# A change to a kernel

A Trainium2 kernel in raw Bass. Each change is traced through the code before it is run; then its result is given, and at the end why.

## The inputs

From the reference program:

~~~python
kernel_name = 'mk_gnn_ffn_d2_gnn_r8_39edf8'
~~~

The reference program's inputs, by name, type and shape:

~~~text
x: float32 [6250, 256]
src: int32 [106250]
dst: int32 [106250]
edge_attr3_1x1: float32 [106250, 1, 1]
L0_gnn_W: float32 [256, 256]
L0_gnn_w_att_src: float32 [1, 4, 64]
L0_gnn_w_att_dst: float32 [1, 4, 64]
L0_ffn_gamma: float32 [256]
L0_ffn_beta: float32 [256]
L0_ffn_Wr: float32 [256, 8]
L0_ffn_br: float32 [8]
L0_ffn_W1: float32 [8, 256, 512]
L0_ffn_b1: float32 [8, 512]
L0_ffn_W2: float32 [8, 512, 256]
L0_ffn_b2: float32 [8, 256]
L1_gnn_W: float32 [256, 256]
L1_gnn_attn_l: float32 [8, 32]
L1_gnn_attn_r: float32 [8, 32]
L1_ffn_Wr: float32 [256, 8]
L1_ffn_br: float32 [8]
L1_ffn_W1: float32 [8, 256, 512]
L1_ffn_b1: float32 [8, 512]
L1_ffn_W2: float32 [8, 512, 256]
L1_ffn_b2: float32 [8, 256]
L1_ffn_gamma: float32 [256]
L1_ffn_beta: float32 [256]
~~~

## The kernel

This version passes the check below. Parts that the changes do not touch are left out, as marked.

~~~python
import concourse.bass as bass
from concourse import mybir
import math
from contextlib import ExitStack, contextmanager
F32 = mybir.dt.float32
BF16 = mybir.dt.bfloat16
F32R = mybir.dt.float32r
I32 = mybir.dt.int32
U32 = mybir.dt.uint32
ALU = mybir.AluOpType
ACT = mybir.ActivationFunctionType
AX = mybir.AxisListType
ENGINE = mybir.EngineType
N = 6250
D = 256
NE = 106250
P = 128
KD = D // P
# ... lines 19 to 22 left out
TB = 125
NB = -(-N // P)
# ... lines 25 to 27 left out
PADN = N + P
NSLOT = 4
AHEAD = 3
G = 104
GT = TILES // G
GTOK = 2 * TB
NG = N // GTOK
E = 8
HID = 512
KH = HID // P
# ... lines 38 to 41 left out
GROUP = 4
# ... lines 43 to 50 left out
ROWS_OF_TILE = 256
SUB = ROWS_OF_TILE // P
NT = (2 * N + E * (ROWS_OF_TILE - 1)) // ROWS_OF_TILE
MOST = -(-N // ROWS_OF_TILE)
REGION = (MOST + 1) * ROWS_OF_TILE
PASSES = ((0, 0), (0, 1), (1, 0))
HEADS = (4, 8)
SBUF_END = 229344
AT_NODES = 24704
AT_W1 = AT_NODES + 20480
AT_W2 = AT_W1 + 4 * E * KD * HID
AT_XP = AT_W2 + 4 * E * KH * D
# ... lines 63 to 81 left out
class Kernel:
# ... lines 83 to 86 left out
    def sem(self, name):
        if name not in self.sems:
            self.sems[name] = self.nc.alloc_semaphore(name=name)
        return self.sems[name]
    def sb(self, name, shape, dt=F32):
        return self.stack.enter_context(self.nc.sbuf_tensor(name, shape, dt))
    def at(self, name, offset, shape, dt=F32):
        return self.nc.alloc_sbuf_tensor_at(name, shape, dt, offset=self.arena + offset)
# ... lines 95 to 102 left out
    def phase(self):
        outer = self.stack
        with ExitStack() as self.stack:
            yield
        self.stack = outer
def emit(nc, a):
# ... lines 109 to 115 stand in the diff
        k.part = k.sb("part", [P, 1])
        k.ones = k.sb("ones", [P, 1])
        k.eps = k.sb("eps", [P, 1])
        k.seg = k.dram("seg_start_penalty", [TILES, P])
        k.segr = k.dram("seg_end_penalty", [TILES, P])
        k.reld = k.dram("rel_rows", [TILES, P], BF16)
# ... lines 122 to 130 left out
        k.yab = k.dram("yab", [1 + 2 * N + ROWS_OF_TILE, D])
# ... lines 132 to 140 left out
        with k.phase():
            k.arena = -(-(SBUF_END - k.nc.sbuf_bytes_remaining) // 32) * 32
            k.srcE = k.sb("srcE1", [P, TILES], I32)
            k.relE = k.sb("relE1", [P, TILES])
            k.n0 = k.sb("n0_1", [1, TILES], I32)
            k.single_row = k.sb("single_row1", [1, TILES])
            k.first_row = k.sb("first_row1", [1, TILES])
            with k.phase():
# ... lines 149 to 154 stand in the diff
                k.zero = k.sb("zero", [P, 1])
                k.blank = k.sb("blank", [P, SUB, D + 1])
                k.expert = k.sb("f0expert", [1, NT], I32)
                k.tile_row = k.sb("f0tile_row", [1, NT], I32)
                k.stage(middle)
# ... lines 160 to 165 left out
def view(words, at, *dims):
    names = "abcde"[:len(dims)]
    part = words[:, at:at + math.prod(dims)]
    return part.rearrange(f"p ({' '.join(names)}) -> p {' '.join(names)}", **dict(zip(names, dims)))
def rows_of(ap, row):
    return ap[bass.ds(row, ROWS), :].rearrange("(b p) d -> p b d", p=TB)
def row_groups(count, size=None):
    size = size or GROUP
    whole, tail = divmod(count, P)
    groups = [(i * P, min(size, whole - i), 0) for i in range(0, whole, size)]
# ... lines 176 to 183 left out
def begin(k):
    nc, a, H = k.nc, k.a, HEADS[0]
    x = a["x"]
    W = D + 2 * H
    S = lambda name: k.sem(f"begin_{name}")
# ... lines 189 to 193 left out
    k.edst = k.dram("edst0", [PADN, 3 * H], BF16)
    with k.phase():
# ... lines 196 to 219 left out
        psT = [k.ps[:, u, 0:KD * P].rearrange("p (h n) -> p h n", h=KD) for u in range(3)]
        psO = [k.ps[:, 3 + u, 0:W] for u in range(3)]
        psW = k.ps[:, 6, 0:512].rearrange("p (h n) -> p h n", h=KD)
        psA = k.ps[:, 7, 0:KD * 2 * H].rearrange("p (h n) -> p h n", h=KD)
        view = lambda ap: ap.rearrange("(g p) e -> p g e", p=G)
        loads = [(dT[:, :, :], view(a["dst_t"])), (prevT[:, :, :], view(a["dst_prev_t"])),
                 (nextT[:, :, :], view(a["dst_next_t"])), (dE[:, :], a["dst_e"]),
# ... lines 227 to 230 left out
        with nc.Block() as block:
            @block.sync
            def _(sp):
# ... lines 234 to 262 left out
                for g in range(NGRP):
# ... lines 264 to 267 left out
                    if g == NGRP - 5:
                        sp.wait_ge(S("step"), PREP)
                        sp.dma_start(view(k.seg), pen[:, :, :]).then_inc(S("kept"), 16)
                        sp.dma_start(view(k.segr), penr[:, :, :]).then_inc(S("kept"), 16)
                        sp.dma_start(view(k.reld), relT[:, :, :]).then_inc(S("kept"), 16)
# ... lines 273 to 286 left out
            def _(dve):
# ... lines 288 to 296 left out
                    dve.sem_inc(S("pause"), 1)
# ... lines 298 to 301 left out
                    dve.sem_inc(S("pause"), 1)
# ... lines 303 to 310 left out
                def rows(g):
                    u = g % XRING
                    dve.wait_ge(S("rstd"), g + 1)
                    dve.sem_inc(S("pause"), 1)
                    for b, n in blocks(g):
                        nc.vector.tensor_scalar(xb[0:n, u, b, :], xb[0:n, u, b, :], mv[0:n, u, b, 0:1], mv[0:n, u, b, 1:2],
                                                ALU.subtract, ALU.mult).then_inc(S("normed"), 1)
# ... lines 318 to 356 left out
            def _(pe):
# ... lines 358 to 368 left out
                def size(m):
# ... lines 370 to 378 left out
                    pe.sem_inc(S("pause"), 1)
# ... lines 380 to 387 left out
                    pe.sem_inc(S("pause"), 1)
# ... lines 389 to 398 left out
            def _(pool):
                nc.gpsimd.memset(k.acc[:, :, :], 0.0).then_inc(S("cleared"), 1)
                pool.wait_ge(S("zpad"), 1)
                pool.dma_start(k.edst[N:PADN, :], zpad[:, :]).then_inc(S("pad"), 16)
                for g, (row, full, tail) in enumerate(groups):
# ... lines 404 to 409 left out
                    pool.sem_inc(S("pause"), 1)
                    nc.gpsimd.tensor_copy(parts[0:n, u, 0:count, 0, :], value).then_inc(S("part0"), 1)
                    pool.wait_ge(S("part0"), g + 1)
                    nc.gpsimd.tensor_tensor(rest[0:n, u, 0:count, 0, :], value, parts[0:n, u, 0:count, 0, :], ALU.subtract).then_inc(S("rest0"), 1)
# ... lines 414 to 416 left out
                    nc.gpsimd.tensor_tensor(rest[0:n, u, 0:count, 1, :], rest[0:n, u, 0:count, 0, :], parts[0:n, u, 0:count, 1, :], ALU.subtract).then_inc(S("rest1"), 1)
# ... lines 418 to 420 left out
                pool.wait_ge(S("cleared"), 1)
            @block.scalar
            def _(act):
# ... lines 424 to 429 left out
                def size(m):
# ... lines 431 to 433 left out
                def turned(m):
# ... lines 435 to 438 left out
                    nc.scalar.copy(xt[:, m % 3, :, 0:n], psT[m % 3][:, :, 0:n]).then_inc(S("xt"), 1)
                def product(m):
# ... lines 441 to 445 left out
                    nc.scalar.copy(tb[0:n, u, b, :], psO[m % 3][0:n, :]).then_inc(S("row"), 1)
# ... lines 447 to 456 left out
def norm_stats(k, dve, tag, x, stats, mv, out, n):
    for b in range(x.shape[1]):
        last = k.nc.vector.bn_stats(stats[:, b, :], x[:, b, :])
    last.then_inc(k.sem(tag + "_stats"), 1)
def norm_var(k, dve, tag, x, stats, mv, out, n):
    dve.wait_ge(k.sem(tag + "_stats"), n)
    dve.sem_inc(k.sem(tag + "_pause"), 1)
    for b in range(x.shape[1]):
        last = k.nc.vector.bn_aggr(mv[:, b, :], stats[:, b, :])
    last.then_inc(k.sem(tag + "_var"), 1)
def norm_root(k, dve, tag, x, stats, mv, out, n):
    dve.wait_ge(k.sem(tag + "_root"), n)
    dve.sem_inc(k.sem(tag + "_pause"), 1)
    k.nc.vector.reciprocal(mv[:, :, 1:2], mv[:, :, 1:2]).then_inc(k.sem(tag + "_rstd"), 1)
def norm_rows(k, dve, tag, x, stats, mv, out, n, each=None, between=None):
    dve.wait_ge(k.sem(tag + "_rstd"), n)
    for b in range(x.shape[1]):
        last = k.nc.vector.tensor_scalar(out[:, b, :], x[:, b, :], mv[:, b, 0:1], mv[:, b, 1:2], ALU.subtract, ALU.mult)
# ... lines 475 to 484 left out
def root_step(k, tag, act, mv, n):
    act.wait_ge(k.sem(tag + "_var"), n)
    k.nc.scalar.activation(mv[:, :, 1:2], mv[:, :, 1:2], ACT.Sqrt, bias=k.eps[0:TB, :]).then_inc(k.sem(tag + "_root"), 1)
def table1(k):
    nc, a, H = k.nc, k.a, HEADS[1]
    W = D + 2 * H
    S = lambda name: k.sem(f"tab_{name}")
# ... lines 492 to 520 left out
    def rows_of_group(ap, g, at=0):
# ... lines 522 to 535 left out
    def first_x(sp):
        sp.wait_ge(k.sem("ex_up"), 2 * NT)
        for g in range(XRING):
            load_x(sp, g)
    def sync(sp):
# ... lines 541 to 553 left out
        sp.wait_ge(k.sem("ex_w1p"), NT)
# ... lines 555 to 570 left out
    def vector(dve):
        nc.vector.memset(zpad[:, :], 0.0).then_inc(S("zpad"), 1)
        def sums(g):
            u = g % XRING
            dve.wait_ge(S(f"x{u}"), 48 * (g // XRING + 1))
            dve.sem_inc(S("pause"), 1)
            for j in range(2):
# ... lines 578 to 580 left out
                last.then_inc(S("half" if j == 0 else "sum"), 1)
                dve.wait_ge(S("half" if j == 0 else "sum"), g + 1)
                dve.sem_inc(S("pause"), 1)
# ... lines 584 to 589 left out
            dve.sem_inc(S("pause"), 1)
# ... lines 591 to 593 left out
        def rows(g):
# ... lines 595 to 600 left out
            dve.sem_inc(S("pause"), 1)
            for b in range(count):
                nc.vector.tensor_scalar(xn[0:n, g % TRING, b, :], xb[0:n, u, b, :], mv[0:n, u, b, 0:1], mv[0:n, u, b, 1:2],
                                        ALU.subtract, ALU.mult).then_inc(S("normed"), 1)
# ... lines 605 to 620 left out
    def tensor(pe):
        pe.wait_ge(S("w"), 32)
        pe.wait_ge(k.sem("ex_evicted"), NT)
# ... lines 624 to 639 left out
            pe.sem_inc(S("pause"), 1)
# ... lines 641 to 649 left out
            pe.sem_inc(S("pause"), 1)
# ... lines 651 to 659 left out
    def gpsimd(pool):
        pool.wait_ge(S("zpad"), 1)
        pool.dma_start(k.edst[N:PADN, :], zpad[:, :]).then_inc(S("pad"), 16)
        for g in range(NGRP):
# ... lines 664 to 668 left out
            pool.sem_inc(S("pause"), 1)
            nc.gpsimd.tensor_copy(parts[0:n, u, 0:count, 0, :], value).then_inc(S("part0"), 1)
            pool.wait_ge(S("part0"), g + 1)
            nc.gpsimd.tensor_tensor(rest[0:n, u, 0:count, 0, :], value, parts[0:n, u, 0:count, 0, :], ALU.subtract).then_inc(S("rest0"), 1)
# ... lines 673 to 675 left out
            nc.gpsimd.tensor_tensor(rest[0:n, u, 0:count, 1, :], rest[0:n, u, 0:count, 0, :], parts[0:n, u, 0:count, 1, :], ALU.subtract).then_inc(S("rest1"), 1)
# ... lines 677 to 679 left out
    def scalar(act):
# ... lines 681 to 684 left out
        def turned(m):
# ... lines 686 to 690 left out
            nc.scalar.copy(xt[:, m % 3, :, 0:n], psT[m % 3][:, :, 0:n]).then_inc(S("xt"), 1)
        def product(m):
            g, b = block_of[m]
            n, u = sizes[g][b], g % TRING
            act.wait_ge(S("product"), m + 1)
            if b == 0 and g >= TRING:
                act.wait_ge(S(f"stored{u}"), 32 * (g // TRING))
            nc.scalar.copy(tb[0:n, u, b, :], psO[m % 3][0:n, :]).then_inc(S("row"), 1)
# ... lines 699 to 705 stand in the diff
            if b == 0 and g + 2 < NGRP:
                root(g + 2)
            turned(m)
            clear(m)
            if m:
# ... lines 711 to 713 left out
def edges(k, layer):
    nc, a, H = k.nc, k.a, HEADS[layer]
# ... lines 716 to 719 left out
    S = lambda name: k.sem(f"edge{layer}_{name}")
    with k.phase():
# ... lines 722 to 749 left out
        ps = k.ps
        psX, psR, psA, psF = ps[0:R, 4, 0:P], ps[:, 5, 0:R], ps[:, 6, 0:R], ps[:, 7, 0:3]
        psCol, psCol2 = ps[0:R, 4, 256:257], ps[0:R, 4, 258:259]
        psFwd, psBack = ps[0:1, 5, P:P + FLAT], ps[0:1, 5, 320:320 + FLAT]
        flat = lambda ap: ap.rearrange("o (h j) -> o h j", h=H)
        hj = lambda ap: ap.rearrange("p (h j) -> p h j", h=H)
        aggr = [ps[:, q, 0:3 * P].rearrange("p (s n) -> p s n", s=3) for q in range(NSLOT)]
        with nc.Block() as block:
            @block.gpsimd
            def _(pool):
                for c in range(CHUNKS):
# ... lines 761 to 764 left out
                    for j in range(CH):
                        row = k.srcE[:, c * CH + j:c * CH + j + 1].bitcast(U32)
                        nc.gpsimd.indirect_dma_start(
                            g[:, u, j, :], None, k.rows, bass.IndirectOffsetOnAxis(ap=row, axis=0),
# ... lines 769 to 772 left out
            def _(sp):
                def load(c, i, u, used=True):
                    _, at0 = nc.values_load_multi_w_load_instructions(
                        k.n0[0:1, bass.ds(c * CH, CH)], engines=[ENGINE.SP], min_val=0, max_val=N - 1,
                        skip_runtime_bounds_check_because="destinations are nodes, clamped at zero on the chip")
# ... lines 778 to 781 left out
                    sem = S(f"loaded{u}")
                    sp.dma_start(relrow[:, u, :].rearrange("p (o n) -> p o n", o=1),
                                 k.reld[bass.ds(rows, CH), :].rearrange("(o t) e -> o (t e)", o=1).rearrange("(z o) n -> z o n", z=1).to_broadcast([P, 1, CH * P])).then_inc(sem, 16)
                    for h in range(H):
                        sp.dma_start(pen[h * CH:(h + 1) * CH, u, :], k.seg[bass.ds(rows, CH), :]).then_inc(sem, 16)
                        sp.dma_start(penr[h * CH:(h + 1) * CH, u, :], k.segr[bass.ds(rows, CH), :]).then_inc(sem, 16)
                    for j in range(CH):
                        sp.dma_start(edw[:, u, j, :], k.edst[bass.ds(at0[j], P), :]).then_inc(sem, 16)
# ... lines 790 to 794 left out
            def act_scores(act, c, i, u):
                n = c + 1
                def first():
                    gathered(act, c, i, u)
                    act.wait_ge(S("zz0"), n)
                    nc.scalar.copy(hj(esrc[:, :]), g[:, u, :, D:W].rearrange("p j h -> p h j")).then_inc(S("esrc"), 1)
                def small():
                    nc.scalar.copy(relc[:, u, :], k.relE[:, bass.ds(c * CH, CH)]).then_inc(S("relc"), 1)
                    nc.scalar.copy(flat(cpen[:, 0:FLAT])[:, :, 1:CH + 1],
                                   k.single_row[0:1, bass.ds(c * CH, CH)].rearrange("o (z j) -> o z j", z=1).to_broadcast([1, H, CH])).then_inc(S("cpen"), 1)
                def expand():
                    act.wait_ge(S("expanded"), n * 4 + 4)
                    act.wait_ge(S("ce"), n * CE - (CE - 1))
                    nc.scalar.copy(hj(ad[:, :]), psA.rearrange("p (j h) -> p h j", h=H)).then_inc(S("ad"), 1)
                def exps():
                    act.wait_ge(S("diff"), n + 1)
                    nc.scalar.activation(wt[:, u, :], dd[:, :], ACT.Exp).then_inc(S("exp"), 1)
                def factor():
# ... lines 813 to 815 left out
                    nc.scalar.activation(frow[:, D:D + H], ce[:, 1, :], ACT.Exp).then_inc(S("frow"), 1)
# ... lines 817 to 821 left out
                    pe.sem_inc(S("pause"), 1)
# ... lines 823 to 856 left out
            def dve_scores(dve, c, i, u):
                n = c + 1
                scan = nc.vector.tensor_tensor_scan
                def one_hot():
                    loaded(dve, i, u)
                    dve.wait_ge(S("expanded"), n * 4)
                    dve.sem_inc(S("pause"), 1)
                    nc.vector.tensor_scalar(pt[:, :], relrow[:, u, :], k.part[:, :], None, ALU.is_equal).then_inc(S("pt"), 1)
# ... lines 865 to 905 left out
                def diff():
# ... lines 907 to 909 left out
                    nc.vector.tensor_tensor(dd[:, :], ll[:, 0, :], ll[:, 1, :], ALU.subtract).then_inc(S("diff"), 1)
# ... lines 911 to 946 left out
            def message_of(dve, c, u, j):
                nc.vector.tensor_tensor(msg[:, j % NSLOT, :].rearrange("p (h d) -> p h d", h=H), g[:, u, j, 0:D].rearrange("p (h d) -> p h d", h=H),
                                        weight(u, j).to_broadcast([P, H, DH]), ALU.mult).then_inc(S("msg_dve"), 1)
# ... lines 950 to 1013 left out
            def _(dve):
                for q in range(NSLOT):
                    nc.vector.memset(ps[:, q, :], 0.0).then_inc(S("added"), 1)
# ... lines 1017 to 1060 left out
def dispatch(k):
    nc, a, H = k.nc, k.a, HEADS[0]
    DH = D // H
    S = lambda name: k.sem(f"n0_{name}")
# ... lines 1065 to 1089 left out
    before = k.sb("n0before", [P, P], BF16)
# ... lines 1091 to 1102 left out
    ps = k.ps
    psX = [ps[:, q, 0:D + H] for q in range(4)]
    psY = [ps[:, 4 + q, 0:KD * P].rearrange("p (h n) -> p h n", h=KD) for q in range(2)]
# ... lines 1106 to 1113 left out
    def sync(sp):
# ... lines 1115 to 1131 left out
        for g in range(NGRP):
# ... lines 1133 to 1137 left out
            if 3 <= g < 3 + E:
                e = g - 3
                sp.dma_start(k.w1[:, e, :, :], a["L0_ffn_W1"][e].rearrange("(h p) n -> p h n", p=P)).then_inc(S("w"), 16)
                sp.dma_start(k.w2[:, e, :, :], a["L0_ffn_W2"][e].rearrange("(c p) n -> p c n", p=P)).then_inc(S("w"), 16)
# ... lines 1142 to 1151 left out
    def tensor(pe):
        def turn_in(g, b):
# ... lines 1154 to 1159 left out
            nc.tensor.transpose(psX[m % 4][0:n, D:D + H], k.acc[0:H, KD, row:row + n], k.ident[0:H, 0:H]).then_inc(S("turned_in"), 1)
# ... lines 1161 to 1165 left out
            pe.sem_inc(S("pause"), 1)
# ... lines 1167 to 1174 left out
            pe.sem_inc(S("pause"), 1)
# ... lines 1176 to 1198 left out
    def scalar(act):
# ... lines 1200 to 1208 left out
        def rows_again(g, b):
            uy, n, m, nb = g % Y0RING, sizes[g][b], first_block[g] + b, len(sizes[g])
            act.wait_ge(S("y"), m + 1)
            if b == 0:
                nc.scalar.copy(y[0:n, uy, 0:nb, :, D], dest[0:n, m:m + nb, :]).then_inc(S("dest"), 1)
            nc.scalar.copy(y[0:n, uy, b, 1, 0:D], y[0:n, uy, b, 0, 0:D]).then_inc(S("y_again"), 1)
# ... lines 1215 to 1223 left out
        def logit(g):
# ... lines 1225 to 1228 left out
            nc.scalar.copy(logits[0:n, g % 2, 0:nb, :], psL[g % 2][0:n, 0:nb, :]).then_inc(S("logit"), 1)
# ... lines 1230 to 1244 left out
            pool.sem_inc(S("pause"), 1)
# ... lines 1246 to 1250 left out
    def vector(dve):
# ... lines 1252 to 1260 left out
            dve.sem_inc(S("pause"), 1)
# ... lines 1262 to 1272 left out
            dve.sem_inc(S("pause"), 1)
# ... lines 1274 to 1276 left out
        def normalise(g, b):
# ... lines 1278 to 1284 left out
            dve.sem_inc(S("pause"), 1)
            nc.vector.tensor_scalar(y[0:n, uy, b, 0, 0:D], xb[0:n, u, b, :], mv[0:n, u, b, 0:1], mv[0:n, u, b, 1:2],
                                    ALU.subtract, ALU.mult).then_inc(S("y"), 1)
        def route_steps(g):
# ... lines 1289 to 1292 left out
            def bias():
                dve.wait_ge(S("logit"), g + 1)
                nc.vector.tensor_tensor(mine, mine, br[0:n, :, :].to_broadcast([n, nb, E]), ALU.add).then_inc(S("biased"), 1)
            def largest():
                dve.wait_ge(S("biased"), g + 1)
                dve.sem_inc(S("pause"), 1)
# ... lines 1299 to 1303 left out
                dve.sem_inc(S("pause"), 1)
# ... lines 1305 to 1313 left out
                dve.sem_inc(S("pause"), 1)
# ... lines 1315 to 1320 left out
            def slots():
                dve.wait_ge(S("counted"), g + 1)
                dve.wait_ge(S("run"), g + 1)
                nc.vector.tensor_tensor(slot[0:n, 0:nb, :], psC[u][0:n, 0:nb, :], k.run[0:n, :, :].to_broadcast([n, nb, E]), ALU.add).then_inc(S("slot"), 1)
            def pick():
                dve.wait_ge(S("slot"), g + 1)
                dve.sem_inc(S("pause"), 1)
# ... lines 1328 to 1333 left out
                dve.sem_inc(S("pause"), 1)
# ... lines 1335 to 1342 left out
        nc.vector.memset(k.zero[:, :], 0.0).then_inc(S("made"), 1)
# ... lines 1344 to 1348 left out
        for s in range(SUB):
            nc.vector.tensor_scalar(k.blank[:, s, D:D + 1], k.part[:, :], float(1 + 2 * N + s * P), None, ALU.add).then_inc(S("made"), 1)
        nc.vector.tensor_scalar(before[:, :], k.iota[:, :], k.part[:, :], None, ALU.is_gt).then_inc(S("made"), 1)
        nc.vector.tensor_scalar(dest[:, :, 1], k.iota[:, 0:NB], float(P), k.part[:, :], ALU.mult, ALU.add).then_inc(S("dest_made"), 1)
# ... lines 1353 to 1356 left out
        dve.wait_ge(S("made"), 8 + SUB)
# ... lines 1358 to 1377 left out
def nodes1(k):
    nc, H = k.nc, HEADS[1]
    DH = D // H
    S = lambda name: k.sem(f"n1_{name}")
# ... lines 1382 to 1387 left out
    size = lambda m: sizes[block_of[m][0]][block_of[m][1]]
# ... lines 1389 to 1395 left out
    with k.phase():
# ... lines 1397 to 1403 left out
        ps = k.ps
        psX = [ps[:, q, 0:D + H] for q in range(4)]
        psY = [ps[:, 4 + q, 0:KD * P].rearrange("p (h n) -> p h n", h=KD) for q in range(3)]
# ... lines 1407 to 1413 left out
        with nc.Block() as block:
# ... lines 1415 to 1433 left out
            def _(pe):
                def turn_in(m):
# ... lines 1436 to 1440 left out
                    nc.tensor.transpose(psX[m % 4][0:n, D:D + H], k.acc[0:H, KD, m * P:m * P + n], k.ident[0:H, 0:H]).then_inc(S("turned_in"), 1)
# ... lines 1442 to 1446 left out
                    pe.sem_inc(S("pause"), 1)
# ... lines 1448 to 1458 left out
            def _(act):
                def exps(m):
# ... lines 1461 to 1466 left out
                    nc.scalar.activation(ex[0:n, q, :], ex[0:n, q, :], ACT.Exp, scale=-1.0).then_inc(S("exp"), 1)
# ... lines 1468 to 1471 left out
                def place(m):
                    n = size(m)
                    act.wait_ge(S("turned_back"), m + 1)
                    nc.scalar.copy(k.acc[:, 0:KD, m * P:m * P + n], psY[m % 3][:, :, 0:n]).then_inc(S("yt"), 1)
# ... lines 1476 to 1504 left out
            def _(dve):
# ... lines 1506 to 1527 left out
                    dve.sem_inc(S("pause"), 1)
# ... lines 1529 to 1531 left out
                def normalise(g):
# ... lines 1533 to 1540 left out
                    dve.sem_inc(S("pause"), 1)
                    for b in range(nb):
                        nc.vector.tensor_scalar(y[0:n, g % 2, b, :], xb[0:n, u, b, :], mv[0:n, u, b, 0:1], mv[0:n, u, b, 1:2],
                                                ALU.subtract, ALU.mult).then_inc(S("y"), 1)
# ... lines 1545 to 1558 left out
def middle(k):
# ... lines 1560 to 1564 left out
    with k.nc.Block() as block:
        @block.sync
        def _(sp):
# ... lines 1568 to 1572 left out
            sp.wait_ge(k.sem("rt_tables"), 1)
            tile_sync(sp, 0, EARLY)
            table_early(sp)
            tile_sync(sp, EARLY, NT)
# ... lines 1577 to 1601 left out
def route(k):
    nc, a = k.nc, k.a
    S = lambda name: k.sem(f"rt_{name}")
    ones8 = k.sb("rt_ones8", [1, E])
    gap = k.sb("rt_gap", [P, NB, 1])
    e2 = k.sb("rt_e2", [P, NB, 1])
    den = k.sb("rt_den", [P, NB, 1])
# ... lines 1609 to 1612 left out
    begun = k.at("rt_begun", AT_XP + 12 * NT * E, [1, E, MOST])
# ... lines 1614 to 1617 left out
    past = k.at("rt_past", AT_XP, [1, NT, E - 1])
    expertf = k.sb("rt_expertf", [1, NT, 1])
    own = k.at("rt_own", AT_XP + 4 * NT * E, [1, NT, E])
    part = k.at("rt_part", AT_XP + 8 * NT * E, [1, NT, E])
    local = k.sb("rt_local", [1, NT, 1])
    limit = k.sb("rt_limit", [1, NT, 1])
    def sync(sp):
        sp.wait_ge(S("end"), 1)
        _, ends = nc.values_load_multi_w_load_instructions(
            end[0:1, 0:E], engines=[ENGINE.SP], min_val=0, max_val=E * REGION - ROWS_OF_TILE,
            skip_runtime_bounds_check_because="a region has a tile more than its expert can fill")
        for e in range(E):
            sp.dma_start(k.xs[bass.ds(ends[e], ROWS_OF_TILE), :].rearrange("(s p) d -> p s d", p=P),
                         k.blank[:, :, :]).then_inc(S("blanks"), 16)
# ... lines 1632 to 1639 stand in the diff
            chain[0] += 1
            ins.then_inc(S("step"), 1)
            dve.wait_ge(S("step"), chain[0])
        dve.wait_ge(k.sem("n0_run"), k.routed)
        nc.vector.tensor_copy(end[:, :], k.run[0:1, 0, :]).then_inc(S("end"), 1)
        nc.vector.memset(ones8[:, :], 1.0)
        nc.vector.tensor_tensor(gap[:, :, :], k.best[:, :, 1:2], k.best[:, :, 0:1], ALU.subtract).then_inc(S("gap"), 1)
        nc.vector.tensor_scalar(start[:, :], k.iota[0:1, 0:MOST], float(ROWS_OF_TILE), None, ALU.mult)
        link(nc.vector.tensor_scalar(region[:, :], k.iota[0:1, 0:E], float(REGION), None, ALU.mult))
        link(nc.vector.tensor_tensor(count[:, :, 0], k.run[0:1, 0, :], region[:, :], ALU.subtract))
        link(nc.vector.tensor_tensor(begun[:, :, :], start[:, :].rearrange("p (z j) -> p z j", z=1).to_broadcast([1, E, MOST]),
                                     count[:, :, :].to_broadcast([1, E, MOST]), ALU.is_lt))
        link(nc.vector.tensor_reduce(tiles[:, :], begun[:, :, :], AX.X, ALU.add))
        link(nc.vector.tensor_tensor_scan(tiles_upto[:, :], ones8[:, :], tiles[:, :], 0.0, ALU.mult, ALU.add))
        link(nc.vector.tensor_tensor(tiles_before[:, 0, :], tiles_upto[:, :], tiles[:, :], ALU.subtract))
        link(nc.vector.tensor_scalar(last_tile[:, 0, :], tiles[:, :], -1.0, 0.0, ALU.add, ALU.max))
        link(nc.vector.tensor_tensor(past[:, :, :], tiles_upto[0:1, 0:E - 1].rearrange("o (z e) -> o z e", z=1).to_broadcast([1, NT, E - 1]),
                                     k.iota[0:1, 0:NT].rearrange("o (t z) -> o t z", z=1).to_broadcast([1, NT, E - 1]), ALU.is_le))
        link(nc.vector.tensor_reduce(expertf[:, :, 0], past[:, :, :], AX.X, ALU.add))
        link(nc.vector.tensor_copy(k.expert[:, :], expertf[:, :, 0]))
        each = k.iota[0:1, 0:E].rearrange("o (z e) -> o z e", z=1).to_broadcast([1, NT, E])
        link(nc.vector.tensor_tensor(own[:, :, :], each, expertf[:, :, :].to_broadcast([1, NT, E]), ALU.is_equal))
        for value, into in ((tiles_before, local), (last_tile, limit)):
            link(nc.vector.tensor_tensor(part[:, :, :], own[:, :, :], value[0:1, :, :].to_broadcast([1, NT, E]), ALU.mult))
            link(nc.vector.tensor_reduce(into[:, :, 0], part[:, :, :], AX.X, ALU.add))
        link(nc.vector.tensor_tensor(local[:, :, 0], k.iota[0:1, 0:NT], local[:, :, 0], ALU.subtract))
        link(nc.vector.tensor_tensor(local[:, :, 0], local[:, :, 0], limit[:, :, 0], ALU.min))
        link(nc.vector.tensor_scalar(local[:, :, 0], local[:, :, 0], float(ROWS_OF_TILE), None, ALU.mult))
        link(nc.vector.scalar_tensor_tensor(local[:, :, 0], expertf[:, :, 0], float(REGION), local[:, :, 0], ALU.mult, ALU.add))
        link(nc.vector.tensor_copy(k.tile_row[:, :], local[:, :, 0]))
        dve.sem_inc(S("tables"), 1)
        dve.wait_ge(S("e2"), 1)
# ... lines 1672 to 1685 stand in the diff
    dest = k.sb("ex_dest", [P, 4, SUB], I32)
# ... lines 1687 to 1699 stand in the diff
        return which
    def expert_of(engine, t):
        return values_of(engine, k.expert, t, E - 1, "a count of seven comparisons")
    def early(sp):
        sp.dma_start(b1[:, :, :], a["L0_ffn_b1"].rearrange("e p c -> p e c")).then_inc(S("b1"), 16)
# ... lines 1705 to 1707 left out
    def sync(sp, first, last):
        for t in range(first, last):
            if t % 4 == 0:
                at = values_of(ENGINE.SP, k.tile_row, t, E * REGION - ROWS_OF_TILE, "a tile of an expert's region")
# ... lines 1712 to 1714 left out
            sp.dma_start(xs[:, t % 2, :, :], k.xs[bass.ds(at[t % 4], ROWS_OF_TILE), :].rearrange("(s p) d -> p s d", p=P)).then_inc(S(f"xs{t % 2}"), 16)
            if t == 1:
                sp.wait_ge(k.sem("n0_turned_in"), NB)
                for e in range(E):
                    sp.dma_start(b2[:, e, :], a["L0_ffn_b2"][e:e + 1, :].to_broadcast([P, D])).then_inc(S("b2"), 16)
    def gpsimd(pool):
        def spread(t):
            pool.wait_ge(S("evicted"), t + 1)
            if t:
                pool.wait_ge(S(f"stored{(t - 1) % 2}"), 16 * SUB * ((t - 1) // 2 + 1))
            pool.sem_inc(S("pause"), 1)
            for s in range(SUB):
                nc.gpsimd.indirect_dma_start(
                    k.yab, bass.IndirectOffsetOnAxis(ap=dest[:, t % 4, s:s + 1].bitcast(U32), axis=0),
                    out[:, t % 2, s, :], None).then_inc(S(f"stored{t % 2}"), 16)
        pool.wait_ge(S("b1"), 16)
        pool.wait_ge(k.sem("rt_tables"), 1)
        pool.wait_ge(k.sem("n0_w"), 32 * E)
        for t in range(NT):
            q = t % 2
# ... lines 1735 to 1741 stand in the diff
            pool.sem_inc(S("pause"), 1)
            mine = k.w1[:, bass.ds(which[t % 4], 1), :, :].rearrange("p o h n -> p (o h) n")
            nc.gpsimd.tensor_tensor(w1p[:, q, 1, :, :], mine, w1p[:, q, 0, :, :], ALU.subtract).then_inc(S("w1p"), 1)
            if t >= 2:
                spread(t - 2)
        for t in range(NT - 2, NT):
            spread(t)
    def landed(sp):
        for q in range(2):
            sp.wait_ge(S(f"stored{q}"), 16 * SUB * (NT // 2))
    def tensor(pe):
        def turn(t):
            q = t % 2
            pe.wait_ge(S(f"xs{q}"), 16 * (t // 2 + 1))
            pe.sem_inc(S("pause"), 1)
            for s in range(SUB):
# ... lines 1758 to 1760 left out
        def up(t):
# ... lines 1762 to 1764 left out
            for c in range(KH):
                for h in range(KD):
                    for m, (v, w) in enumerate(PASSES):
                        last = nc.tensor.matmul(psH[q][c], w1p[:, q, v, h, c * P:(c + 1) * P], xp[:, q, w, h, :],
                                                start=(h == 0 and m == 0), stop=(h == KD - 1 and m == 2))
                if c % 2:
# ... lines 1771 to 1783 stand in the diff
        turn(0)
        turn(1)
        up(0)
        for t in range(NT):
            if t % 4 == 0:
                which = expert_of(ENGINE.PE, t)
            if t + 2 < NT:
                turn(t + 2)
            if t + 1 < NT:
                up(t + 1)
            down(t, which[t % 4])
    def scalar(act):
        def high(t, e):
            q = t % 2
            nc.scalar.copy(w1p[:, q, 0, :, :], k.w1[:, bass.ds(e, 1), :, :].rearrange("p o h n -> p (o h) n")).then_inc(S("w1_high"), 1)
        def gelu(t):
            q = t % 2
            if t >= 2:
                act.wait_ge(S("down"), t - 1)
            act.wait_ge(S("b1s"), t + 1)
            for c in range(KH):
# ... lines 1805 to 1819 stand in the diff
        for t in range(NT):
            gelu(t)
            if t + 2 < NT:
# ... lines 1823 to 1829 stand in the diff
            q = t % 2
            dve.wait_ge(S("turned"), t + 1)
            if t >= 4:
                dve.wait_ge(S(f"stored{q}"), 16 * SUB * (t // 2 - 1))
            dve.sem_inc(S("pause"), 1)
            nc.vector.tensor_copy(dest[:, t % 4, :], xs[:, q, :, D]).then_inc(S("dest"), 1)
            if t >= 2:
                dve.wait_ge(S("up"), 2 * t - 2)
                dve.sem_inc(S("pause"), 1)
# ... lines 1839 to 1842 left out
            dve.sem_inc(S("pause"), 1)
            nc.vector.tensor_copy(xp[:, q, 0, :, :], xT[:, q, :, :]).then_inc(S("x_high"), 1)
            dve.wait_ge(S("x_high"), t + 1)
            dve.sem_inc(S("pause"), 1)
            nc.vector.tensor_tensor(xp[:, q, 1, :, :], xT[:, q, :, :], xp[:, q, 0, :, :], ALU.subtract).then_inc(S("xp"), 1)
        def evict(t, e):
            q = t % 2
            dve.wait_ge(S("down"), t + 1)
# ... lines 1851 to 1863 stand in the diff
    return sync, tensor, scalar, gpsimd, vector, early, landed
def ffn1(k):
    nc, a = k.nc, k.a
    S = lambda name: k.sem(f"f1_{name}")
    K = 2
    w1 = k.sb("f1w1", [P, K, KD, HID])
    w2 = k.sb("f1w2", [P, K, KH, D])
    w2s = w2
    b1 = k.sb("f1b1", [P, K, KH])
    b2 = k.sb("f1b2", [1, K, D])
# ... lines 1874 to 1892 left out
    hT = k.sb("f1hT", [P, 2, K, KH, GTOK])
    w1p = k.sb("f1w1p", [P, 2, K, KD, HID], F32R)
    w2p = k.sb("f1w2p", [P, 2, K, KH, D], F32R)
    xp = k.sb("f1xp", [P, 2, 2, KD, GTOK], F32R)
    hp = k.sb("f1hp", [P, 2, 2, K, KH, GTOK], F32R)
    ps = k.ps
    psH = [[ps[:, 2 * q + c // 2, (c % 2) * 256:(c % 2) * 256 + GTOK] for c in range(KH)] for q in range(2)]
    psY = [ps[0:TB, 4 + q, 0:2 * D].rearrange("p (t d) -> p t d", t=2) for q in range(2)]
    with nc.Block() as block:
        @block.sync
        def _(sp):
            for dst, src in [(gamma[:, 0, :], a["L1_ffn_gamma"].to_broadcast([TB, D])), (beta[:, 0, :], a["L1_ffn_beta"].to_broadcast([TB, D])),
# ... lines 1905 to 1910 left out
            for j in range(K):
                sp.dma_start(w1[:, j, :, :], a["L1_ffn_W1"][bass.ds(which[j], 1), :, :].rearrange("o (h p) n -> p (o h) n", p=P)).then_inc(S("w"), 16)
                sp.dma_start(w2[:, j, :, :], a["L1_ffn_W2"][bass.ds(which[j], 1), :, :].rearrange("o (c p) n -> p (o c) n", p=P)).then_inc(S("w"), 16)
                sp.dma_start(b1[:, j, :], a["L1_ffn_b1"][bass.ds(which[j], 1), :, :].rearrange("o p c -> p (o c)")).then_inc(S("w"), 16)
                sp.dma_start(b2[:, j, :], a["L1_ffn_b2"][bass.ds(which[j], 1), :]).then_inc(S("w"), 16)
        @block.tensor
        def _(pe):
            for h in range(KD):
                last = nc.tensor.matmul(ps[:, 0, h:h + 1], k.ysum[:, h * P:(h + 1) * P], k.ones[:, :], start=True, stop=True)
# ... lines 1920 to 1922 left out
            for h in range(KD):
                last = nc.tensor.matmul(ps[0:1, 1, 0:E], mean[:, h:h + 1], wr[:, h, :], start=(h == 0), stop=(h == KD - 1))
            last.then_inc(S("logit_ps"), 1)
            pe.wait_ge(S("pair"), 1)
            nc.tensor.matmul(ps[:, 2, 0:K], ones[:, :], pair[:, 0:K], start=True, stop=True).then_inc(S("pcol_ps"), 1)
            pe.wait_ge(S("b2m"), 1)
            for j in range(K):
                last = nc.tensor.matmul(ps[0:TB, 3, 0:D], ones[:, 0:TB], b2m[:, j, :], start=(j == 0), stop=(j == K - 1))
            last.then_inc(S("bias_ps"), 1)
        @block.gpsimd
        def _(pool):
# ... lines 1934 to 1936 left out
            nc.gpsimd.tensor_tensor(w1p[:, 1, :, :, :], w1[:, :, :, :], w1p[:, 0, :, :, :], ALU.subtract).then_inc(S("w1p"), 1)
            pool.wait_ge(S("w1p"), 2)
        @block.scalar
        def _(act):
            act.wait_ge(S("mean_ps"), 1)
            nc.scalar.mul(mean[:, :], ps[:, 0, 0:KD], 1.0 / N).then_inc(S("mean"), 1)
            for n in range(2):
                act.wait_ge(S("shifted"), n + 1)
                nc.scalar.activation(row[:, 2, :], row[:, 1, :], ACT.Exp).then_inc(S("ex"), 1)
            act.wait_ge(S("gap"), 1)
            nc.scalar.activation(pair[:, 3:4], pair[:, 2:3], ACT.Exp).then_inc(S("ex"), 1)
        @block.vector
        def _(dve):
# ... lines 1950 to 1957 left out
            def softmax(n):
                link(nc.vector.tensor_reduce(row[:, 4, 0:1], row[:, 0, :], AX.X, ALU.max))
                nc.vector.tensor_scalar(row[:, 1, :], row[:, 0, :], row[:, 4, 0:1], None, ALU.subtract).then_inc(S("shifted"), 1)
# ... lines 1961 to 1972 left out
            nc.vector.tensor_tensor(pair[:, 2:3], best[:, 1:2], best[:, 0:1], ALU.subtract).then_inc(S("gap"), 1)
# ... lines 1974 to 1983 left out
            nc.vector.tensor_scalar(b2m[:, 1, :], b2[:, 1, :], pcol[0:1, 1:2], None, ALU.mult).then_inc(S("b2m"), 1)
# ... lines 1985 to 1989 left out
    with nc.Block() as block:
# ... lines 1991 to 2012 left out
        def _(pe):
            pe.sem_inc(S("down"), 2)
            pe.sem_inc(S("up"), 2 * K)
            def up(g, q):
                pe.wait_ge(S("xp"), g + 1)
                for j in range(K):
                    pe.wait_ge(S("gelu"), g * K + (j + 1))
# ... lines 2020 to 2025 left out
            def down(g, q):
                pe.wait_ge(S("hp"), g * K + K)
# ... lines 2028 to 2034 left out
                last.then_inc(S("down"), 1)
# ... lines 2036 to 2042 left out
        def _(act):
            act.sem_inc(S("gelu"), 2)
            def gelu(g, q):
                act.wait_ge(S("down"), g + 1)
                for j in range(K):
# ... lines 2048 to 2050 left out
                    last.then_inc(S("gelu"), 1)
                    act.wait_ge(S("gelu"), g * K + (j + 3))
                    act.sem_inc(S("pause"), 1)
                    nc.scalar.copy(hp[:, q, 0, j, :, :], hT[:, q, j, :, :]).then_inc(S("h_high"), 1)
# ... lines 2055 to 2061 left out
        def _(dve):
            dve.sem_inc(S("read"), 2)
# ... lines 2064 to 2066 left out
            def finish(g, i, q):
# ... lines 2068 to 2072 left out
                dve.wait_ge(S("down"), n + 2)
                nc.vector.tensor_tensor(yg[:, q, :, :], psY[q], yg[:, q, :, :], ALU.add).then_inc(S("read"), 1)
# ... lines 2075 to 2082 left out
            def split_x(g, q):
                dve.wait_ge(S("up"), g * K + K)
                dve.sem_inc(S("pause"), 1)
# ... lines 2086 to 2088 left out
                dve.sem_inc(S("pause"), 1)
                nc.vector.tensor_tensor(xp[:, q, 1, :, :], mine, xp[:, q, 0, :, :], ALU.subtract).then_inc(S("xp"), 1)
            def split_h(g, q):
                for j in range(K):
                    dve.wait_ge(S("h_high"), g * K + (j + 1))
                    dve.sem_inc(S("pause"), 1)
                    nc.vector.tensor_tensor(hp[:, q, 1, j, :, :], hT[:, q, j, :, :], hp[:, q, 0, j, :, :], ALU.subtract).then_inc(S("hp"), 1)
# ... lines 2096 to 2132 left out
        H = HEADS[layer]
# ... lines 2134 to 2159 left out
~~~

## The check

Each version is built for the chip and then run in the instruction-level simulator with its race detector on. The run must end, and the outputs must be finite and agree with the reference within bounds. A version can fail by a data race, a semaphore race, a deadlock, NaN or inf, wrong values, a read of memory that it has not written, or a refusal by the build. The simulator fills memory that was never written with NaN and refuses most reads of bytes that still belong to an earlier tile.

## Change 1, to the kernel above

~~~diff
--- before.py
+++ after.py
@@ -109,7 +109,9 @@
     k = Kernel(nc, a)
     with k.root:
         k.ps = k.root.enter_context(nc.psum_tensor("ps", [P, 8, 512], F32))
-        k.acc = k.sb("acc", [P, 3, PADN])
+        k.acc_at = -(-(SBUF_END - k.nc.sbuf_bytes_remaining) // 32) * 32
+        k.sb("acc_arena", [P, 3 * PADN + 8])
+        k.acc = k.nc.alloc_sbuf_tensor_at("acc", [P, 3, PADN], F32, offset=k.acc_at)
         k.ident = k.sb("ident", [P, P])
         k.iota = k.sb("iota", [P, P])
         k.iota_b = k.sb("iota_b", [P, P], BF16)
@@ -149,6 +151,7 @@
                 k.sb("arena", [P, (AT_END - 4 * 5 * TILES) // 4])
                 k.w1 = k.at("f0w1", AT_W1, [P, E, KD, HID])
                 k.w2 = k.at("f0w2", AT_W2, [P, E, KH, D])
+                k.w2p = k.nc.alloc_sbuf_tensor_at("f0w2p", [P, E, KH, 2, D], F32R, offset=k.acc_at)
                 k.share = k.sb("share", [P, NB, 2])
                 k.best = k.sb("best", [P, NB, 2])
                 k.run = k.sb("run", [P, 1, E])
@@ -699,7 +702,7 @@
         def clear(m):
             cols = slice(m * CLEAR, min(PADN, (m + 1) * CLEAR))
             if cols.start < PADN:
-                nc.scalar.copy(k.acc[0:H, KD, cols], k.zero[0:H, :].to_broadcast([H, cols.stop - cols.start])).then_inc(S("cleared"), 1)
+                nc.scalar.copy(k.acc[:, :, cols], k.zero[:, :].rearrange("p (h n) -> p h n", h=1).to_broadcast([P, 3, cols.stop - cols.start])).then_inc(S("cleared"), 1)
         root(0)
         root(1)
         for m, (g, b) in enumerate(block_of):
@@ -1632,8 +1635,13 @@
     def landed(sp):
         sp.wait_ge(S("blanks"), 16 * E)
     def scalar(act):
-        act.wait_ge(S("gap"), 1)
-        nc.scalar.activation(e2[:, :, :], gap[:, :, :], ACT.Exp).then_inc(S("e2"), 1)
+        act.wait_ge(k.sem("n0_w"), 32 * E)
+        act.wait_ge(k.sem("n0_turned_in"), NB)
+        for e in range(E):
+            nc.scalar.copy(k.w2p[:, e, :, 0, :], k.w2[:, e, :, :]).then_inc(S("w2_high"), 1)
+            if e == 0:
+                act.wait_ge(S("gap"), 1)
+                nc.scalar.activation(e2[:, :, :], gap[:, :, :], ACT.Exp).then_inc(S("e2"), 1)
     def vector(dve):
         chain = [0]
         def link(ins):
@@ -1672,14 +1680,16 @@
         link(nc.vector.tensor_scalar(den[:, :, :], e2[:, :, :], 1.0, None, ALU.add))
         link(nc.vector.reciprocal(k.share[:, :, 0:1], den[:, :, :]))
         link(nc.vector.tensor_tensor(k.share[:, :, 1:2], k.share[:, :, 0:1], e2[:, :, :], ALU.mult))
+        for e in range(E):
+            dve.wait_ge(S("w2_high"), e + 1)
+            dve.sem_inc(S("pause"), 1)
+            nc.vector.tensor_tensor(k.w2p[:, e, :, 1, :], k.w2[:, e, :, :], k.w2p[:, e, :, 0, :], ALU.subtract).then_inc(S("w2_low"), 1)
     return sync, scalar, vector, landed
 def experts(k):
     nc, a = k.nc, k.a
     S = lambda name: k.sem(f"ex_{name}")
-    spare = k.acc[:, KD, :]
-    PIECE = -(-PADN // NT)
     b1 = k.sb("ex_b1", [P, E, KH])
-    b2 = view(spare, 0, E, D)
+    b2 = view(k.acc[:, KD, :], 2 * E * KH * D - KD * PADN, E, D)
     gamma = k.sb("ex_gamma", [P, KD])
     beta = k.sb("ex_beta", [P, KD])
     xs = k.sb("ex_xs", [P, 2, SUB, D + 1])
@@ -1687,13 +1697,14 @@
     w1p = k.at("ex_w1p", AT_NODES, [P, 2, 2, KD, HID], F32R)
     b1s = k.sb("ex_b1s", [P, 2, KH])
     xT = k.at("ex_xT", AT_NODES + 16 * KD * HID, [P, 2, KD, ROWS_OF_TILE])
-    hT = view(spare, E * D + 2 * SUB * D, 2, KH, ROWS_OF_TILE)
+    hT = k.at("ex_hT", AT_W2, [P, 2, KH, ROWS_OF_TILE])
+    hp = k.at("ex_hp", AT_W2 + 8 * KH * ROWS_OF_TILE, [P, 2, 2, KH, ROWS_OF_TILE], F32R)
     xp = k.at("ex_xp", AT_XP, [P, 2, 2, KD, ROWS_OF_TILE], F32R)
-    out = view(spare, E * D, 2, SUB, D)
+    out = k.at("ex_out", AT_W2 + 24 * KH * ROWS_OF_TILE, [P, 2, SUB, D])
     ps = k.ps
     psX = [ps[:, q, 0:KD * ROWS_OF_TILE].rearrange("p (h n) -> p h n", h=KD) for q in range(2)]
     psH = [[ps[:, 2 + 2 * q + c // 2, (c % 2) * ROWS_OF_TILE:(c % 2 + 1) * ROWS_OF_TILE] for c in range(KH)] for q in range(2)]
-    psY = [ps[:, 6 + q, 0:SUB * D].rearrange("p (s d) -> p s d", s=SUB) for q in range(2)]
+    psY = ps[:, 6:6 + SUB, :]
     def values_of(engine, table, t, most, why):
         _, which = nc.values_load_multi_w_load_instructions(
             table[0:1, t:t + 4], engines=[engine], min_val=0, max_val=most, skip_runtime_bounds_check_because=why)
@@ -1735,7 +1746,7 @@
             if t % 4 == 0:
                 which = expert_of(ENGINE.Pool, t)
             if t >= 2:
-                pool.wait_ge(S("gelu"), t - 1)
+                pool.wait_ge(S("gelu"), 2 * t - 2)
                 pool.sem_inc(S("pause"), 1)
             nc.gpsimd.tensor_copy(b1s[:, q, :], b1[:, bass.ds(which[t % 4], 1), :].rearrange("p o c -> p (o c)")).then_inc(S("b1s"), 1)
             pool.wait_ge(S("w1_high"), t + 1)
@@ -1771,13 +1782,15 @@
                     last.then_inc(S("up"), 1)
         def down(t, e):
             q = t % 2
-            pe.wait_ge(S("gelu"), t + 1)
-            if t >= 2:
-                pe.wait_ge(S("evicted"), t - 1)
+            pe.wait_ge(S("hp"), 2 * t + 2)
+            if t:
+                pe.wait_ge(S("evicted"), t)
             for s in range(SUB):
                 for c in range(KH):
-                    last = nc.tensor.matmul(psY[q][:, s, :], hT[:, q, c, s * P:(s + 1) * P],
-                                            k.w2[:, bass.ds(e, 1), c, :].rearrange("p o n -> p (o n)"), start=(c == 0), stop=(c == KH - 1))
+                    nc.tensor.matmul(psY[:, s, :], hp[:, q, 0, c, s * P:(s + 1) * P],
+                                     k.w2p[:, bass.ds(e, 1), c, :, :].rearrange("p o v d -> p (o v d)"), start=(c == 0), stop=False)
+                    last = nc.tensor.matmul(psY[:, s, 0:D], hp[:, q, 1, c, s * P:(s + 1) * P],
+                                            k.w2p[:, bass.ds(e, 1), c, 0, :].rearrange("p o d -> p (o d)"), start=False, stop=(c == KH - 1))
             last.then_inc(S("down"), 1)
         pe.wait_ge(k.sem("rt_tables"), 1)
         pe.wait_ge(k.sem("n0_w"), 32 * E)
@@ -1805,15 +1818,17 @@
                 if c % 2 == 0:
                     act.wait_ge(S("up"), 2 * t + 1 + c // 2)
                 last = nc.scalar.activation(hT[:, q, c, :], psH[q][c], ACT.Gelu, bias=b1s[:, q, c:c + 1])
-            last.then_inc(S("gelu"), 1)
-        def clear(t):
-            cols = slice(t * PIECE, min(PADN, (t + 1) * PIECE))
-            nc.scalar.copy(k.acc[:, 0:KD, cols], k.zero[:, :].rearrange("p (h n) -> p h n", h=1).to_broadcast([P, KD, cols.stop - cols.start])).then_inc(S("cleared"), 1)
+                if c % 2:
+                    last.then_inc(S("gelu"), 1)
+                    act.wait_ge(S("gelu"), 2 * t + 1 + c // 2)
+                    act.sem_inc(S("pause"), 1)
+                    nc.scalar.copy(hp[:, q, 0, c - 1:c + 1, :], hT[:, q, c - 1:c + 1, :]).then_inc(S("h_high"), 1)
         act.wait_ge(k.sem("rt_tables"), 1)
         act.wait_ge(k.sem("n0_w"), 32 * E)
         act.wait_ge(k.sem("n0_turned_in"), NB)
         act.wait_ge(k.sem("n0_y"), NB)
         k.rows_kept(act)
+        act.wait_ge(k.sem("rt_w2_low"), E)
         which = expert_of(ENGINE.Activation, 0)
         high(0, which[0])
         high(1, which[1])
@@ -1823,7 +1838,6 @@
                 if (t + 2) % 4 == 0:
                     which = expert_of(ENGINE.Activation, t + 2)
                 high(t + 2, which[(t + 2) % 4])
-            clear(t)
     def vector(dve):
         dve.wait_ge(S("norm"), 32)
         def scale(t):
@@ -1851,13 +1865,26 @@
             if t >= 2:
                 dve.wait_ge(S(f"stored{q}"), 16 * SUB * (t // 2))
             dve.sem_inc(S("pause"), 1)
-            nc.vector.tensor_tensor(out[:, q, :, :], psY[q], b2[:, bass.ds(e, 1), :].to_broadcast([P, SUB, D]), ALU.add).then_inc(S("evicted"), 1)
+            nc.vector.tensor_tensor(out[:, q, :, :], psY[:, :, 0:D], b2[:, bass.ds(e, 1), :].to_broadcast([P, SUB, D]), ALU.add).then_inc(S("half"), 1)
+            dve.wait_ge(S("half"), t + 1)
+            dve.sem_inc(S("pause"), 1)
+            nc.vector.tensor_tensor(out[:, q, :, :], psY[:, :, D:2 * D], out[:, q, :, :], ALU.add).then_inc(S("evicted"), 1)
+        def split_h(t):
+            q = t % 2
+            if t >= 2:
+                dve.wait_ge(S("down"), t - 1)
+            for n in range(2):
+                dve.wait_ge(S("h_high"), 2 * t + n + 1)
+                dve.sem_inc(S("pause"), 1)
+                part = slice(2 * n, 2 * n + 2)
+                nc.vector.tensor_tensor(hp[:, q, 1, part, :], hT[:, q, part, :], hp[:, q, 0, part, :], ALU.subtract).then_inc(S("hp"), 1)
         scale(0)
         scale(1)
         dve.wait_ge(S("b2"), 16 * E)
         for t in range(NT):
             if t % 4 == 0:
                 which = expert_of(ENGINE.DVE, t)
+            split_h(t)
             if t + 2 < NT:
                 scale(t + 2)
             evict(t, which[t % 4])
~~~

### Trace

1. The diff in order:
   - `acc` becomes a fixed-offset tensor inside a new `acc_arena`.
   - `f0w2p` is laid over `acc`.
   - The table `clear` now zeroes all three planes of `acc`.
   - The route `scalar` copies the high part of w2 and computes `e2` after the first copy. The route `vector` makes the low part (`rt_w2_high`, `rt_w2_low`).
   - `b2` moves inside `acc`; `hT`, `hp` and `out` move to AT_W2; `psY` becomes banks 6 and 7 together.
   - The pool gelu count changes.
   - `down` uses split operands.
   - `gelu` is counted by halves and adds `h_high`. The expert `clear` goes.
   - `evict` takes two steps (`half`, `evicted`), and `split_h` is new (`hp`).

2. Does `w2p` fit over `acc` without touching `b2`? PADN is 6378, so `acc` has 19134 words. `w2p` has 8·4·2·256 = 16384 words. `b2` starts at word 16384 − 12756 = 3628 of plane 2 and ends at 5676, below 6378. The arena has 19142 words; the 32 spare bytes cover rounding `acc_at` up to 32. The growth is small. No overlap.

3. The AT_W2 area is 32768 bytes. `hT` takes 0–8192, `hp` is 2·2·4·256·4 = 16384 bytes at 8192–24576, and `out` is 4096 bytes at 24576–28672. All lie inside the old `k.w2`. Can `hT` overwrite w2 before it has been split? ACT waits `rt_w2_low` ≥ 8 before any gelu, and each DVE subtraction had waited for ACT's own `w2_high`. Both readers have finished. DVE's first `out` write follows `down`, which follows `hp`, so it is ordered too.

4. Who still uses `acc` when `w2p` is written? The route scalar waits `n0_turned_in` ≥ NB, and the last transpose of each block's `turn_in` carries that increment; matmuls complete in program order. w2 has landed by `n0_w` ≥ 32·E. The omitted dispatch lines could hide another use of `acc`; no printed line shows one.

5. Do the route waits close a circle? ACT does copy 0, waits `gap` (DVE issues it before `tables`), does `e2`, then seven copies. DVE waits `e2`, finishes the share, then takes `w2_high` 1 to 8. ACT then waits `w2_low`. No wait points backwards.

6. Operands of `down`: `hp` and `w2p` are F32R, written by F32R-typed copies and subtractions. For each `s` the first product fills 512 columns of bank 6+s with `start` at c=0, and the second adds to columns 0:256 with `start=False`. The Trainium skill's PSUM page says `first_mm` clears the bank's bits over the quadrants written, and later matmuls add where bits are set. The order c=0 wide, c=0 narrow, c=1 wide and so on therefore sums properly: 0:256 gets hh+lh, 256:512 gets hl. Columns 256:512 never get a matmul with `stop=True`; that page says `last_mm` has no observable effect. Each bank's last matmul does carry stop. One bank is the legal maximum width, and it is met exactly.

7. Is `psY` safe now that it is not doubled? `down(t)` waits `evicted` ≥ t: down(1) waits 1, down(NT−1) waits NT−1. `evicted` sits on the second addition, which reads columns D:2D, and DVE's first read has finished by the `half` wait. No PE write meets a DVE read in banks 6 and 7. Each DVE add has one PSUM input and one SBUF input, which is legal. The in-place read of `out` follows `half` ≥ t+1.

8. The gelu halves: at t=0, c=1 raises `gelu` to 1 and waits 1; c=3 raises it to 2 and waits 2. At t=5 the waits are 11 and 12. The pool before overwriting `b1s` at t waits 2t−2: t=2 needs 2, which is all of gelu(0). Correct. The lines at the head of `up` are left out. Could one hold an old `gelu` count and free `psH` early? ACT issues `high(t)` after gelu(t−2); the pool's `w1p` for t waits `w1_high` ≥ t+1 and the gelu count 2t−2. If `up` waits for w1p, as its operand needs, the order holds whatever old count stands there.

9. Reuse of `hT` and `hp`: gelu(t) waits `down` ≥ t−1, so down(t−2) is complete. It had waited `hp` ≥ 2t−2, hence both subtractions of t−2, hence both ACT copies. `split_h(t)` has the same `down` wait for its low plane. Reads of `hT` after gelu go through `gelu` on ACT and `h_high` on DVE. Ordered.

10. Deadlock over the loop. DVE trip 0: `split_h(0)` needs gelu(0), which needs up(0), issued before PE's loop and fed by scale(0). Then scale(2) needs turn(2), which comes ahead of down(0). evict(0) needs down(0), which needs hp 2, already given. Middle trip t: split_h(t) needs up(t), issued in PE trip t−1 before down(t−1). Its xp came from scale(t) in DVE trip t−2, and its w1p from pool trip t, behind spread(t−3), which needs evict(t−3). PE's up(t+1) needs pool trip t+1, behind spread(t−2) and evict(t−2). Both evicts come before split_h(t). Last trip: no scale; `evict` needs `down(NT−1)` with `hp` ≥ 2·NT, all given. No cycle.

11. The table phase: does `clear` zero `w2p`, `b2` or anything pending? clear(0) follows turned(0) on ACT. The transposes follow PE's wait `ex_evicted` ≥ NT, so w2p and b2 reads have ended. The data path behind them starts at `x{u}` ≥ 48. The waits of those yab loads on the stores are left out. CLEAR's coverage of PADN is the same `cols` as before, so removing the expert `clear` leaves no plane uncleared. The operand shapes are [P,3,n] on both sides. No printed line waits on `ex_cleared`.

12. The new `out` in the w2 area is read by scatter DMAs after the last evict. Table buffers could lie there, but their placements are left out. The printed rows and copies depend on loads of the expert rows. No printed overlap remains.

13. Nothing printed fails. The riskiest new access is ACT's write of `w2p` over `acc` during routing, closed by `act.wait_ge(k.sem("n0_turned_in"), NB)`. Next is the write of `hT` over w2, closed by the `rt_w2_low` wait. What remains is the unseen part: the total number of semaphores, omitted users of `acc`, and table placements. The forecast is a pass.

Verdict before the run: it passes the check (chance of passing: 80 in 100).

### Result

The version passed the check. It also gave the right result on a Trainium2 chip.

## Why change 1 passed

A near version read memory that it had not written, or went out of bounds:

~~~text
RuntimeError: Attempt to read data for sbuf tensor acc_49 (id: 7) accessed memory that's potentially conflicting with
  - f0w2p_35877 (line 154, 
~~~

From that version to this one:

~~~diff
--- before.py
+++ after.py
@@ -703,7 +703,5 @@
             cols = slice(m * CLEAR, min(PADN, (m + 1) * CLEAR))
             if cols.start < PADN:
-                size = cols.stop - cols.start
-                nc.scalar.copy(k.acc[:, 0:KD, cols], k.zero[:, :].rearrange("p (h n) -> p h n", h=1).to_broadcast([P, KD, size])).then_inc(S("cleared"), 1)
-                nc.scalar.copy(k.acc[0:H, KD, cols], k.zero[0:H, :].to_broadcast([H, size])).then_inc(S("cleared"), 1)
+                nc.scalar.copy(k.acc[:, :, cols], k.zero[:, :].rearrange("p (h n) -> p h n", h=1).to_broadcast([P, 3, cols.stop - cols.start])).then_inc(S("cleared"), 1)
         root(0)
         root(1)
~~~

Putting `f0w2p` at `k.acc_at` means that `acc` must be written again, under its own name, before layer 1 uses it. `f0w2p` has 8·4·2·256 = 16384 words per partition. It therefore covers planes 0 and 1 (12756 words) and 3628 words of plane 2, on all 128 partitions.

The old plane-2 clear wrote only `k.acc[0:H, KD, cols]`, 8 partitions. The base kernel had no `f0w2p` over `acc`. This version clears `k.acc[:, :, cols]` with a source of shape `[P, 3, ...]`, so all 128 partitions of all three planes belong to `acc` again.

The near version differs only there. It cleared `k.acc[:, 0:KD, cols]` and `k.acc[0:H, KD, cols]`, which leaves partitions 8 to 127 of plane 2 uncleared. Its message says that a read of `acc_49` met bytes of `f0w2p_35877`. The message does not name the reader. Likely it is layer 1's edge accumulation, whose `aggr` views hold three planes; its add is left out.

The deciding rule comes from the check's statement and the message: most reads of bytes that still belong to an earlier tile are refused.

The clear does not destroy live weights, because the table's `tensor` waits `ex_evicted` for `NT`, and ACT issues each clear after `turned(m)`.

The trace in hindsight. The forecast was right. Step 11 decided it, but only partly. It established that `cols` covers `PADN`, that both operands are `[P,3,n]`, and that the clears follow `ex_evicted`. It never compared the old `0:H` with the new full partition range, which is what the near version's failure turns on.

The sizes in steps 2 and 3 and the counts in steps 7 to 10 recount correctly.

Steps 4, 8, 11 and 12 rested partly on left-out lines: other users of `acc`, the waits at the head of `up`, the waits of the yab loads, and the table placements. The simulator pass settles these for the checker, and the stated correct result on the chip shows no harm there.

To carry over. When a second tensor is laid over an accumulator, compare the bytes it covers, plane by plane and over all partitions, with what the later clear writes under the accumulator's name. The old narrow clear left the other partitions of plane 2 holding `b2`, `hT` and `out`, which were views of `acc` itself; once those bytes belong to another tensor, such a clear may no longer be enough.
